# A change to a kernel

A Trainium2 kernel in Tile. Each change is traced through the code before it is run; then its result is given, and at the end why.

## The inputs

From the reference program:

~~~python
kernel_name = 'mk_recurrent_d1_jaxref_r4_34a3f0'
~~~

The reference program's inputs, by name, type and shape:

~~~text
L0_attn_x: float32 [4, 2048, 256]
L0_attn_Wq: float32 [256, 256]
L0_attn_bq: float32 [256]
L0_attn_Wk: float32 [256, 256]
L0_attn_bk: float32 [256]
L0_attn_Wv: float32 [256, 256]
L0_attn_bv: float32 [256]
L0_attn_gamma: float32 [1]
L0_ffn_w_gate: float32 [704, 256]
L0_ffn_w_up: float32 [704, 256]
L0_ffn_w_down: float32 [256, 704]
~~~

## The kernel

This version passes the check below.

~~~python
from contextlib import ExitStack
import concourse.bass as bass
import concourse.tile as tile
from concourse import mybir
from concourse.masks import make_identity
from concourse._compat import with_exitstack
F32 = mybir.dt.float32
BF16 = mybir.dt.bfloat16
F16 = mybir.dt.float16
AF = mybir.ActivationFunctionType
ALU = mybir.AluOpType
AX = mybir.AxisListType
LN_EPS = 1e-5
ATT_EPS = 1e-6
MIN_SCALE = 1e-12
BLK = 16
F16_EXPONENT = 0x7C00
DOWN = 1.0 - 3 * 2.0**-24
@with_exitstack
def kernel_body(
    ctx: ExitStack,
    tc: tile.TileContext,
    x: bass.AP,
    wq: bass.AP,
    bq: bass.AP,
    wk: bass.AP,
    bk: bass.AP,
    wv: bass.AP,
    bv: bass.AP,
    gamma: bass.AP,
    w_gate: bass.AP,
    w_up: bass.AP,
    w_down: bass.AP,
    out: bass.AP,
):
    nc = tc.nc
    B, C, L = x.shape
    FF = w_gate.shape[0]
    P = 128
    T = 2
    GT = T * P
    NG = C // GT
    N = B * NG
    KC = L // P
    NB = FF // 64
    HF = T * FF
    NIC = HF // P
    CB = P // BLK
    NS = NIC + T * L // P
    I32 = mybir.dt.int32
    U16 = mybir.dt.uint16
    ctx.enter_context(tc.manual_schedule())
    const = ctx.enter_context(tc.tile_pool(name="const", bufs=1))
    small = ctx.enter_context(tc.tile_pool(name="small", bufs=3))
    tok = ctx.enter_context(tc.tile_pool(name="tok", bufs=1))
    alg = ctx.enter_context(tc.tile_pool(name="alg", bufs=1))
    ps_tp = ctx.enter_context(tc.tile_pool(name="ps_tp", bufs=2, space=bass.MemoryType.PSUM))
    ps_gu = ctx.enter_context(tc.tile_pool(name="ps_gu", bufs=2, space=bass.MemoryType.PSUM))
    ps_od = ctx.enter_context(tc.tile_pool(name="ps_od", bufs=2, space=bass.MemoryType.PSUM))
    dram = ctx.enter_context(tc.tile_pool(name="dram", bufs=2, space=bass.MemoryType.DRAM))
    ps_at = ctx.enter_context(tc.tile_pool(name="ps_at", bufs=1, space=bass.MemoryType.PSUM))
    ps_gr = ctx.enter_context(tc.tile_pool(name="ps_gr", bufs=1, space=bass.MemoryType.PSUM))
    def group_of(t: bass.AP, n: int) -> bass.AP:
        b, g = divmod(n, NG)
        return t[b, g * GT : (g + 1) * GT, :].rearrange("(p t) d -> p t d", t=T)
    x_sb = {}
    def load_x(n: int):
        if n < N:
            xt = tok.tile([P, T, L], F32, tag="x", name=f"x_{n}", bufs=6)
            nc.sync.dma_start(xt, group_of(x, n))
            x_sb[n] = xt
    x_last = {}
    def reload_x(n: int):
        if 0 <= n < N:
            x_last[n] = tok.tile([P, T, L], F32, tag="xl", name=f"xl_{n}", bufs=3)
            nc.sync.dma_start(x_last[n], group_of(x, n))
    chunks = [(j0, min(4, NB - j0)) for j0 in range(0, NB, 4)]
    wgu_n = []
    load_x(0)
    for j0, nb in chunks:
        if j0 == 4:
            for n in range(1, 4):
                load_x(n)
        w = tok.tile([P, HF], F32, tag="h", name=f"wgu_n{j0}", bufs=4)
        rows = slice(j0 * 64, (j0 + nb) * 64)
        for p0, part, queue in ((0, w_gate, nc.scalar), (64, w_up, nc.sync)):
            queue.dma_start(
                w[p0 : p0 + 64, 0 : nb * L].rearrange("p (j k) -> p j k", k=L),
                part[rows, :].rearrange("(j p) k -> p j k", p=64),
            )
        wgu_n.append(w)
    wqk_n = const.tile([P, 2, KC, L], F32, tag="wqk_n", name="wqk_n")
    nc.sync.dma_start(wqk_n[:, 0], wq.rearrange("(t p) k -> p t k", p=P))
    nc.sync.dma_start(wqk_n[:, 1], wk.rearrange("(t p) k -> p t k", p=P))
    wv_sb = const.tile([P, KC, L + 2], F32, tag="wv", name="wv_sb")
    for i in range(2):
        o = i * (P + 1)
        nc.sync.dma_start(
            wv_sb[:, :, o : o + P], wv[:, i * P : (i + 1) * P].rearrange("(t p) k -> p t k", p=P)
        )
    bqk_col = const.tile([P, 2 * KC], F32, tag="bqk", name="bqk_col")
    nc.sync.dma_start(bqk_col[:, 0:KC], bq.rearrange("(c p) -> p c", p=P))
    nc.sync.dma_start(bqk_col[:, KC:], bk.rearrange("(c p) -> p c", p=P))
    nc.sync.dma_start(wv_sb[:, :, P], bv.rearrange("(c p) -> p c", p=P))
    gam = const.tile([P, 1], F32, tag="gam", name="gam")
    nc.sync.dma_start(gam, gamma.partition_broadcast(P))
    load_x(4)
    load_x(5)
    load_x(6)
    ident = const.tile([P, P], F32, tag="ident", name="ident")
    make_identity(nc, ident)
    nc.gpsimd.memset(wv_sb[:, :, L + 1 : L + 2], 1.0)
    xns = []
    for i in range(5):
        xn = const.tile([P, T, L + 1], F32, tag=f"xn{i}", name=f"xn{i}")
        nc.gpsimd.memset(xn[:, :, L : L + 1], 1.0)
        xns.append(xn)
    nc.scalar.activation(small.tile([P, 1], F32, tag="warm", name="warm"), ident[:, 0:1], AF.Silu)
    def largest(sc: bass.AP, src: bass.AP):
        nc.vector.tensor_reduce(
            sc, src.rearrange("p a (n k) -> p a n k", k=BLK), AX.X, ALU.max, apply_absolute_value=True
        )
    def inverse(sc: bass.AP, nm: str, turned=None) -> bass.AP:
        n = sc.shape[1]
        tag = "invw" if turned is None else "inv"
        inv = small.tile([P, NS * CB], F32, tag=tag, name=f"inv_{nm}", bufs=2)[:, 0:n]
        nc.vector.tensor_scalar(sc, sc, 1.0 / 6.0, MIN_SCALE, ALU.mult, ALU.max)
        if turned is None:
            nc.vector.reciprocal(inv, sc)
        else:
            nc.vector.reciprocal(inv.rearrange("p (g b) -> p g b", b=CB), turned)
        return inv
    def over(src: bass.AP, inv: bass.AP, F: int, kind: str, nm: str, sc=None):
        a = src.shape[1]
        most = T * L if kind == "x" else HF
        tag, bufs = {"x": ("yx", 2), "h": ("yh", 1), "w": ("hqt", 2)}[kind]
        y = tok.tile([P, most], F32, tag=tag, name=f"y_{nm}", bufs=bufs)[:, 0:F]
        nc.vector.scalar_tensor_tensor(
            y.rearrange("p (a n k) -> p a n k", a=a, k=BLK),
            src.rearrange("p a (n k) -> p a n k", k=BLK),
            DOWN,
            inv.rearrange("p (a n) -> p a n", a=a).unsqueeze(3).to_broadcast([P, a, F // a // BLK, BLK]),
            ALU.mult,
            ALU.mult,
        )
        return sc, y, F, kind, nm
    def scaled(src: bass.AP, F: int, kind: str, nm: str, multiplier=nc.vector):
        n, a = F // BLK, src.shape[1]
        most = T * L if kind == "x" else HF
        sc = small.tile([P, most // BLK], F32, tag="scx" if kind == "x" else "sch", name=f"sc_{nm}")[:, 0:n]
        largest(sc, src)
        inv = inverse(sc, nm)
        if multiplier is nc.vector:
            return over(src, inv, F, kind, nm, sc)
        nc.vector.tensor_scalar(inv, inv, DOWN, None, ALU.mult)
        y = tok.tile([P, most], F32, tag="hqt", name=f"y_{nm}", bufs=2)[:, 0:F]
        multiplier.tensor_tensor(
            y.rearrange("p (a n k) -> p a n k", a=a, k=BLK),
            src.rearrange("p a (n k) -> p a n k", k=BLK),
            inv.rearrange("p (a n) -> p a n", a=a).unsqueeze(3).to_broadcast([P, a, n // a, BLK]),
            ALU.mult,
        )
        return sc, y, F, kind, nm
    def short(state):
        sc, y, F, kind, nm = state
        most = T * L if kind == "x" else HF
        t = tok.tile([P, most], F16, tag="tx" if kind == "x" else "th", name=f"t_{nm}", bufs=2)[:, 0:F]
        upper = y.bitcast(BF16).rearrange("p (f two) -> p f two", two=2)[:, :, 1]
        nc.scalar.activation(t, upper, AF.Copy, scale=1.0 + 2.0**-9)
        return t
    def on_grid(state, t):
        sc, y, F, kind, nm = state
        most = T * L if kind == "x" else HF
        m = tok.tile([P, most], BF16, tag="mx" if kind == "x" else "mh", name=f"m_{nm}")[:, 0:F]
        nc.vector.tensor_scalar(m.bitcast(U16), t.bitcast(U16), F16_EXPONENT, None, ALU.bitwise_and)
        nc.vector.tensor_scalar(m, m.bitcast(F16), 1.0, 96.0, ALU.max, ALU.mult)
        q = t.bitcast(BF16)
        nc.vector.tensor_tensor(q, m, t, ALU.add)
        nc.vector.tensor_tensor(q, q, m, ALU.subtract)
        return q
    def rounded(state, t, multiplier=nc.vector) -> bass.AP:
        return rescaled(state, on_grid(state, t), multiplier)
    def rescaled(state, q, multiplier=nc.vector) -> bass.AP:
        sc, y, F, kind, nm = state
        multiplier.tensor_tensor(
            y.rearrange("p (n k) -> p n k", k=BLK),
            q.rearrange("p (n k) -> p n k", k=BLK),
            sc.unsqueeze(2).to_broadcast([P, F // BLK, BLK]),
            ALU.mult,
        )
        return y
    def inv_sqrt(dst: bass.AP, v: bass.AP, nm: str):
        first = inv_sqrt_first(v, nm)
        inv_sqrt_steps(dst, v, *first)
    def inv_sqrt_first(v: bass.AP, nm: str):
        shape = list(v.shape)
        y = small.tile(shape, F32, tag=f"isq_y{shape}", name=f"isq_y_{nm}")
        r = small.tile(shape, F32, tag=f"isq_r{shape}", name=f"isq_r_{nm}")
        nc.vector.tensor_scalar(y.bitcast(I32), v.bitcast(I32), 1, None, ALU.logical_shift_right)
        nc.vector.tensor_scalar(
            y.bitcast(I32), y.bitcast(I32), -1.0, float(0x5F3759DF), ALU.mult, ALU.add
        )
        return y, r
    def inv_sqrt_steps(dst: bass.AP, v: bass.AP, y: bass.AP, r: bass.AP):
        for i in range(3):
            nc.gpsimd.tensor_tensor(r, y, y, ALU.mult)
            nc.gpsimd.tensor_tensor(r, r, v, ALU.mult)
            nc.gpsimd.tensor_scalar(r, r, -0.5, 1.5, ALU.mult, ALU.add)
            nc.gpsimd.tensor_tensor(y if i < 2 else dst, y, r, ALU.mult)
    stats, xnt, xqt, hs, gates = {}, {}, {}, {}, {}
    grams, whole, ready = {}, {}, {}
    def statistics(*ns: int):
        ns = [n for n in ns if n < N]
        if not ns:
            return
        K = T * len(ns)
        mv = small.tile([P, 3 * T, 2], F32, tag="mv", name=f"mv_{ns[0]}")[:, 0:K, :]
        st = small.tile([P, 3 * T, 6], F32, tag="bn", name=f"bn_{ns[0]}", bufs=2)[:, 0:K, :]
        for i, n in enumerate(ns):
            for t in range(T):
                nc.vector.bn_stats(st[:, i * T + t, :], x_sb[n][:, t, :])
        for i in range(K):
            nc.vector.bn_aggr(mv[:, i, :], st[:, i, :])
        ve = small.tile([P, 3 * T], F32, tag="ve", name=f"ve_{ns[0]}", bufs=2)[:, 0:K]
        nc.vector.tensor_scalar(ve, mv[:, :, 1], LN_EPS, None, ALU.add)
        return ns, mv, ve, inv_sqrt_first(ve, f"ln{ns[0]}")
    def deviations(state):
        if state is None:
            return
        ns, mv, ve, first = state
        K = T * len(ns)
        rstd = small.tile([P, 3 * T], F32, tag="rstd", name=f"rstd_{ns[0]}")[:, 0:K]
        shift = small.tile([P, 3 * T], F32, tag="shift", name=f"shift_{ns[0]}")[:, 0:K]
        nc.gpsimd.tensor_scalar(shift, mv[:, :, 0], -1.0, None, ALU.mult)
        inv_sqrt_steps(rstd, ve, *first)
        nc.gpsimd.tensor_tensor(shift, shift, rstd, ALU.mult)
        for i, n in enumerate(ns):
            part = slice(i * T, (i + 1) * T)
            stats[n] = rstd[:, part], shift[:, part]
    def normalize(n: int):
        if n >= N:
            return
        rstd, shift = stats.pop(n)
        for t in range(T):
            nc.scalar.activation(
                xns[n % len(xns)][:, t, 0:L],
                x_sb[n][:, t, :],
                AF.Identity,
                scale=rstd[:, t : t + 1],
                bias=shift[:, t : t + 1],
            )
    def evict(dst: bass.AP, src: bass.AP):
        nc.scalar.copy(dst, src)
    def gram_step(n: int):
        if n >= N:
            return
        b, g = divmod(n, NG)
        if g == 0:
            grams[b] = ps_gr.tile([P, 512], F32, tag="gram", name=f"gram_{b}")
        xn = xns[n % len(xns)]
        for t in range(T):
            for c, o in ((0, 0), (1, L + 1)):
                nc.tensor.matmul(
                    grams[b][:, o : o + L + 1 - c * P],
                    xn[:, t, c * P : (c + 1) * P],
                    xn[:, t, c * P : L + 1],
                    start=(g == 0 and t == 0 and c == 0),
                    stop=(g == NG - 1 and t == T - 1),
                    skip_group_check=True,
                )
    def turn_xn(n: int):
        if n >= N:
            return
        xn = xns[n % len(xns)]
        tp = ps_tp.tile([P, 512], F32, tag="tp", name=f"tp_xn{n}")
        for c in range(KC):
            for t in range(T):
                o = c * GT + t * P
                nc.tensor.transpose(tp[:, o : o + P], xn[:, t, c * P : (c + 1) * P], ident)
        xt = tok.tile([P, KC, GT], F32, tag="xnt", name=f"xnt_{n}", bufs=11)
        evict(xt.rearrange("p c t -> p (c t)"), tp)
        xnt[n] = xt
    def tokens(n: int) -> bass.AP:
        return xns[n % len(xns)][:, :, 0:L]
    def scale_x(n: int):
        return scaled(tokens(n), T * L, "x", f"x{n}")
    def xqt_tile(n: int):
        xqt[n] = tok.tile([P, T, KC, P], F32, tag="xqt", name=f"xqt_{n}", bufs=2)
        return xqt[n].rearrange("p t c k -> p (t c k)")
    def turn_xq(n: int, xq: bass.AP):
        tp = ps_tp.tile([P, 512], F32, tag="tp", name=f"tp_xq{n}")
        for o in range(0, T * L, P):
            nc.tensor.transpose(tp[:, o : o + P], xq[:, o : o + P], ident)
        evict(xqt_tile(n), tp)
    scales, spread_sc, turned = {}, {}, {}
    def scale_h(n: int, m: int = N):
        ng = NS if m < N else NIC
        scales[n] = small.tile([P, NS * CB], F32, tag="scs", name=f"scs_{n}", bufs=2)[:, 0 : ng * CB]
        sc = scales[n].rearrange("p (b g) -> p g b", b=CB)
        src = hs.pop(n).rearrange("p (t f) -> p t f", t=T)
        largest(sc[:, 0:NIC, :], src)
        if m < N:
            largest(sc[:, NIC:, :], tokens(m))
        inv = inverse(scales[n], f"h{n}", sc)
        inv_x[n] = inv[:, NIC * CB :]
        return over(src, inv[:, 0 : NIC * CB], HF, "h", f"h{n}")
    inv_x = {}
    def scale_x_of(n: int, h: int):
        return over(tokens(n), inv_x.pop(h), T * L, "x", f"x{n}")
    def turn_scales(key):
        sc = scales.pop(key)
        n = sc.shape[1]
        tp = ps_tp.tile([P, 512], F32, tag="tp", name=f"tp_sc{key}")
        nc.tensor.transpose(tp[0:n, 0:P], sc, ident)
        st = small.tile([P, P], F32, tag="sct", name=f"sct_{key}", bufs=2)
        evict(st[0:n, :], tp[0:n, 0:P])
        there = dram.tile([NS * CB, P], F32, tag="there", name=f"there_{key}")
        nc.sync.dma_start(there[0:n, :], st[0:n, :])
        se = tok.tile([P, NS * P], F32, tag="se", name=f"se_{key}", bufs=2)[:, 0 : n * BLK]
        nc.sync.dma_start(
            se,
            there[0:n, :]
            .rearrange("(b g) t -> b (g t)", b=CB)
            .unsqueeze(1)
            .to_broadcast([CB, BLK, n * BLK]),
        )
        se = se.rearrange("p (g t) -> p g t", t=P)
        spread_sc[key] = se
    def turn_q(kind: str, n: int, q: bass.AP):
        F = q.shape[1]
        qt = tok.tile([P, F // P, P], BF16, tag=f"qt{kind}", name=f"qt_{kind}{n}", bufs=2 if kind == "h" else 1)
        nc.sync.dma_start_transpose(qt, q)
        turned[kind, n] = qt
    def rescale_x(n: int, key: int):
        nc.vector.tensor_tensor(
            xqt_tile(n),
            turned.pop(("x", n)).rearrange("p g t -> p (g t)"),
            spread_sc[key][:, NIC:, :].rearrange("p g t -> p (g t)"),
            ALU.mult,
        )
    def rescale_h(n: int):
        ht = tok.tile([P, HF], F32, tag="hqt", name=f"hqt_{n}", bufs=2)
        hqt[n] = ht.rearrange("p (g t) -> p g t", t=P)
        nc.vector.tensor_tensor(
            ht,
            turned.pop(("h", n)).rearrange("p g t -> p (g t)"),
            spread_sc[n][:, 0:NIC, :].rearrange("p g t -> p (g t)"),
            ALU.mult,
        )
    def gate_up(n: int, t: int, j0: int, nb: int):
        if n not in hs:
            hs[n] = tok.tile([P, HF], F32, tag="h", name=f"h_{n}", bufs=4)
        gu = ps_gu.tile([P, 512], F32, tag="gu", name=f"gu_{n}_{t}_{j0}")
        for c in range(KC):
            nc.tensor.matmul(
                gu[:, : nb * P],
                xqt[n][:, t, c, :],
                wgu[:, c, j0 * P : (j0 + nb) * P],
                start=(c == 0),
                stop=(c == KC - 1),
            )
        pair = gu[:, : nb * P].rearrange("p (j s f) -> p j s f", s=2, f=64)
        si = tok.tile([P, 4, 64], F32, tag="si", name=f"si_{n}_{t}_{j0}", bufs=3)
        nc.scalar.activation(si[:, :nb, :], pair[:, :, 0, :], AF.Silu)
        up = tok.tile([P, 4, 64], F32, tag="up", name=f"up_{n}_{t}_{j0}", bufs=3)
        nc.scalar.copy(up[:, :nb, :], pair[:, :, 1, :])
        o = t * FF + j0 * 64
        nc.gpsimd.tensor_tensor(
            hs[n][:, o : o + nb * 64],
            si[:, :nb, :].rearrange("p j f -> p (j f)"),
            up[:, :nb, :].rearrange("p j f -> p (j f)"),
            ALU.mult,
        )
    hqt = {}
    def down(n: int):
        od = ps_od.tile([P, T, L], F32, tag="od", name=f"dn_{n}")
        half = NIC // T
        for t in range(T):
            for i in range(half + 1):
                nc.tensor.matmul(
                    od[:, t, :],
                    hqt[n][:, t * half + i, :],
                    wdt[:, t * (half + 1) + i, :],
                    start=(i == 0),
                    stop=(i == half),
                )
        hqt.pop(n)
        return od
    def gate_of(n: int, od):
        gate = tok.tile([P, T, L], F32, tag="gate", name=f"gate_{n}", bufs=7)
        nc.scalar.activation(gate, od, AF.Silu)
        gates[n] = gate
    zero = alg.tile([P, 512], BF16, tag="zero", name="zero")
    nc.gpsimd.memset(zero, 0.0)
    def open_bank(pool, tag: str):
        od = pool.tile([P, 512], F32, tag=tag, name=f"zero_{tag}")
        nc.tensor.matmul(od, zero[:, 0:P], zero, start=True, stop=True)
    def preset(n: int, pool=ps_at, tag: str = "at"):
        m_b = whole[n // NG][1]
        ready[n] = pool.tile([P, T, L], F32, tag=tag, name=f"at_{n}")
        nc.scalar.copy(ready[n], m_b.unsqueeze(1).to_broadcast([P, T, L]))
    def attend(n: int):
        M = whole[n // NG][0]
        xt = xnt.pop(n)
        for t in range(T):
            for c in range(KC):
                nc.tensor.matmul(
                    ready[n][:, t, :],
                    xt[:, c, t * P : (t + 1) * P],
                    M[:, c, :],
                    start=False,
                    stop=(c == KC - 1),
                    skip_group_check=True,
                )
    def gated(n: int, od):
        nc.vector.tensor_tensor(gates[n], gates[n], od, ALU.mult)
    def finish(n: int, adder):
        if n < 0:
            return
        gate = gates.pop(n)
        adder.tensor_tensor(gate, gate, x_last.pop(n), ALU.add)
        to_store.append((n, gate))
    to_store = []
    def store():
        while to_store:
            n, gate = to_store.pop()
            nc.sync.dma_start(group_of(out, n), gate)
    def spread_rows(dst: bass.AP, t: bass.AP, nm: str):
        ps = ps_tp.tile([P, 512], F32, tag="tp", name=f"pb_{nm}")
        for c in range(KC):
            nc.tensor.transpose(
                ps[:, c * P : (c + 1) * P], t[:, c : c + 1].to_broadcast([P, P]), ident
            )
        evict(dst, ps[:, 0:L])
    def attention(b: int):
        gram = grams[b]
        S = alg.tile([P, KC, L + 1], F32, tag="S", name=f"S_{b}")
        evict(S[:, 0, :], gram[:, 0 : L + 1])
        evict(S[:, 1, P : L + 1], gram[:, L + 1 : L + 2 + P])
        yield
        yield
        yield
        ps = ps_tp.tile([P, 512], F32, tag="tp", name=f"pS_{b}")
        nc.tensor.transpose(ps[:, 0:P], S[:, 0, P:L], ident)
        evict(S[:, 1, 0:P], ps[:, 0:P])
        u_b = alg.tile([P, L], F32, tag="row", name=f"ub_{b}", bufs=2)
        spread_rows(u_b, S[:, :, L], f"u{b}")
        n2 = small.tile([P, 2 * KC], F32, tag="n2", name=f"n2_{b}", bufs=1)
        ru = small.tile([P, 2 * KC], F32, tag="ru", name=f"ru_{b}", bufs=1)
        Q = alg.tile([P, KC, L], F32, tag="Q", name=f"Q_{b}")
        yield
        yield
        xs = []
        for i, (pool, tag) in enumerate(
            ((ps_od, "od"), (ps_tp, "tp"), (ps_tp, "tp"), (ps_od, "od"))
        ):
            ps = pool.tile([P, 512], F32, tag=tag, name=f"px_{b}_{i}")
            for k in range(KC):
                nc.tensor.matmul(
                    ps[:, 0 : L + 1],
                    wqkt[:, k, i * P : (i + 1) * P],
                    S[:, k, :],
                    start=(k == 0),
                    stop=(k == KC - 1),
                )
            xs.append(ps)
        yield
        yield
        yield
        for i, ps in enumerate(xs):
            s, t = divmod(i, KC)
            prod = alg.tile([P, L], F32, tag="prod", name=f"prod_{b}_{i}")
            nc.vector.scalar_tensor_tensor(
                prod,
                ps[:, 0:L],
                1.0,
                wqk_n[:, s, t, :],
                ALU.mult,
                ALU.mult,
                accum_out=n2[:, i : i + 1],
            )
            nc.vector.tensor_copy(ru[:, i : i + 1], ps[:, L : L + 1])
            if s == 0:
                nc.vector.scalar_tensor_tensor(
                    Q[:, t, :], u_b, bqk_col[:, i : i + 1], ps[:, 0:L], ALU.mult, ALU.add
                )
        yield
        r = small.tile([P, 2 * KC], F32, tag="r", name=f"r_{b}", bufs=1)
        nc.vector.tensor_tensor(r, ru, nb_col, ALU.add)
        nc.vector.tensor_tensor(ru, ru, r, ALU.add)
        nc.vector.tensor_tensor(ru, ru, bqk_col, ALU.mult)
        nc.vector.tensor_tensor(n2, n2, ru, ALU.add)
        inv = small.tile([P, 2 * KC], F32, tag="invn", name=f"inv_{b}", bufs=1)
        inv_sqrt(inv, n2, f"n{b}")
        nc.gpsimd.tensor_tensor(r, r, inv, ALU.mult)
        yield
        yield
        yield
        yield
        for t in range(KC):
            nc.vector.tensor_scalar(Q[:, t, :], Q[:, t, :], inv[:, t : t + 1], None, ALU.mult)
        yield
        ps = ps_tp.tile([P, KC, L], F32, tag="tp", name=f"pq_{b}")
        for k in range(KC):
            for t in range(KC):
                nc.tensor.transpose(
                    ps[:, k, t * P : (t + 1) * P], Q[:, t, k * P : (k + 1) * P], ident
                )
        R = alg.tile([P, KC, L], F32, tag="S", name=f"R_{b}")
        evict(R, ps)
        yield
        yield
        r_b = alg.tile([P, L], F32, tag="row", name=f"rb_{b}", bufs=2)
        spread_rows(r_b, r[:, 0:KC], f"r{b}")
        ps = ps_od.tile([P, KC, L], F32, tag="od", name=f"pa_{b}")
        for c in range(KC):
            j = slice(L + c * P, L + (c + 1) * P)
            for k in range(KC):
                nc.tensor.matmul(
                    ps[:, c, :], wqkt[:, k, j], R[:, k, :], start=(k == 0), stop=(k == KC - 1)
                )
        yield
        yield
        yield
        G1 = alg.tile([P, KC, L], F32, tag="G1", name=f"G1_{b}")
        for c in range(KC):
            i = KC + c
            nc.vector.scalar_tensor_tensor(
                G1[:, c, :], r_b, bqk_col[:, i : i + 1], ps[:, c, :], ALU.mult, ALU.add
            )
            nc.vector.tensor_scalar(
                G1[:, c, :], G1[:, c, :], inv[:, i : i + 1], 1.0, ALU.mult, ALU.add
            )
        pts = []
        for t in range(KC):
            ps = ps_tp.tile([P, 512], F32, tag="tp", name=f"pm_{b}_{t}")
            for k in range(KC):
                nc.tensor.matmul(
                    ps[:, 0 : L + 2],
                    G1[:, k, t * P : (t + 1) * P],
                    wv_sb[:, k, :],
                    start=(k == 0),
                    stop=(k == KC - 1),
                )
            pts.append(ps)
        yield
        yield
        yield
        tg = small.tile([P, KC], F32, tag="tg", name=f"tg_{b}", bufs=1)
        for t, ps in enumerate(pts):
            nc.vector.scalar_tensor_tensor(
                tg[:, t : t + 1], r[:, t : t + 1], ATT_EPS, ps[:, L + 1 : L + 2], ALU.mult, ALU.add
            )
        nc.vector.reciprocal(tg, tg)
        nc.vector.tensor_scalar(tg, tg, gam, None, ALU.mult)
        MT = alg.tile([P, KC, L + 1], F32, tag="Q", name=f"MT_{b}")
        for t, ps in enumerate(pts):
            d = slice(t * (P + 1), t * (P + 1) + P)
            rest = slice(0, P + 1) if t else slice(P, L + 1)
            nc.vector.scalar_tensor_tensor(
                MT[:, t, d], ps[:, d], tg[:, t : t + 1], ident, ALU.mult, ALU.add
            )
            nc.vector.tensor_scalar(MT[:, t, rest], ps[:, rest], tg[:, t : t + 1], None, ALU.mult)
        yield
        ps = ps_tp.tile([P, KC, L], F32, tag="tp", name=f"pM_{b}")
        for k in range(KC):
            o = k * (P + 1)
            for t in range(KC):
                nc.tensor.transpose(ps[:, k, t * P : (t + 1) * P], MT[:, t, o : o + P], ident)
        M = alg.tile([P, KC, L], F32, tag="M", name=f"M_{b}", bufs=2)
        evict(M, ps)
        m_b = alg.tile([P, L], F32, tag="mrow", name=f"mb_{b}", bufs=2)
        spread_rows(m_b, MT[:, :, P], f"m{b}")
        whole[b] = M, m_b
    wgu = const.tile([P, KC, NB * P], F32, tag="wgu", name="wgu")
    def scale_gu(i: int, multiplier):
        nb = chunks[i][1]
        return scaled(wgu_n[i][:, 0 : nb * L].unsqueeze(1), nb * L, "w", f"gu{i}", multiplier)
    def turn_gu(i: int, wz):
        j0, nb = chunks[i]
        for c in range(KC):
            tp = ps_tp.tile([P, 512], F32, tag="tp", name=f"tp_gu{j0}_{c}")
            for j in range(nb):
                nc.tensor.transpose(
                    tp[:, j * P : (j + 1) * P], wz[:, j * L + c * P : j * L + (c + 1) * P], ident
                )
            evict(wgu[:, c, j0 * P : (j0 + nb) * P], tp[:, : nb * P])
    wdt = const.tile([P, NIC + 1, L], F32, tag="wdt", name="wdt")
    def turn_d(wdz):
        half = NIC // T
        H = P // 2
        ends = small.tile([P, KC, P], F32, tag="ends", name="ends", bufs=1)
        w3 = wdz.rearrange("p (t f) -> p t f", t=KC)
        nc.scalar.copy(ends[:, :, 0:H], w3[:, :, FF - H : FF])
        nc.scalar.copy(ends[:, :, H:P], w3[:, :, 0:H])
        nc.gpsimd.memset(wdt[H:P, half, :], 0.0)
        nc.gpsimd.memset(wdt[0:H, half + 1, :], 0.0)
        for i in range(0, NIC - 1, 2):
            tp = ps_tp.tile([P, 512], F32, tag="tp", name=f"tp_d{i}")
            at = [i + k if i + k < half else i + k + 2 for k in range(2)]
            for k in range(2):
                f0 = at[k] * P if at[k] < half else (at[k] - half - 2) * P + H
                for t in range(KC):
                    nc.tensor.transpose(
                        tp[:, k * L + t * P : k * L + (t + 1) * P], w3[:, t, f0 : f0 + P], ident
                    )
            for k in range(2):
                evict(wdt[:, at[k], :], tp[:, k * L : (k + 1) * L])
        tp = ps_tp.tile([P, 512], F32, tag="tp", name="tp_d")
        for t in range(KC):
            nc.tensor.transpose(tp[:, t * P : (t + 1) * P], ends[:, t, :], ident)
        evict(wdt[0:H, half, :], tp[0:H, 0:L])
        evict(wdt[H:P, half + 1, :], tp[H:P, 0:L])
    wqkt = const.tile([P, KC, 2 * L], F32, tag="wqkt", name="wqkt")
    def turn_qk():
        for c in range(KC):
            tp = ps_tp.tile([P, 512], F32, tag="tp", name=f"tp_qk{c}")
            for s in range(2):
                for t in range(KC):
                    o = s * L + t * P
                    nc.tensor.transpose(
                        tp[:, o : o + P], wqk_n[:, s, t, c * P : (c + 1) * P], ident
                    )
            evict(wqkt[:, c, :], tp)
    nb_col = const.tile([P, 2 * KC], F32, tag="nb", name="nb_col")
    def spread_biases():
        nc.gpsimd.tensor_scalar(nb_col, bqk_col, float(C), None, ALU.mult)
    def pieces(n: int, i: int):
        for t in range(T):
            gate_up(n, t, *chunks[i])
    open_bank(ps_at, "at")
    deviations(statistics(0))
    w0 = scale_gu(0, nc.vector)
    normalize(0)
    tw = short(w0)
    deviations(statistics(1, 2, 3))
    s_x = scale_x(0)
    tx = short(s_x)
    gram_step(0)
    turn_xn(0)
    wz = rounded(w0, tw)
    normalize(1)
    xz = rounded(s_x, tx)
    turn_gu(0, wz)
    turn_xq(0, xz)
    w1 = scale_gu(1, nc.gpsimd)
    pieces(0, 0)
    gram_step(1)
    normalize(2)
    s_x = scale_x(1)
    tx = short(s_x)
    tw = short(w1)
    w2 = scale_gu(2, nc.gpsimd)
    turn_xn(1)
    gram_step(2)
    turn_xn(2)
    normalize(3)
    wz = rounded(w1, tw)
    tw = short(w2)
    turn_gu(1, wz)
    turn_xq(1, rounded(s_x, tx))
    moments = statistics(4, 5, 6)
    pieces(0, 1)
    deviations(moments)
    gram_step(3)
    turn_xn(3)
    wz = rounded(w2, tw)
    pieces(1, 0)
    turn_gu(2, wz)
    s_x = scale_x(2)
    normalize(4)
    tx = short(s_x)
    pieces(1, 1)
    wd_n = tok.tile([P, NS * P], F32, tag="se", name="wd_n", bufs=2)[:, 0:HF]
    nc.sync.dma_start(
        wd_n.rearrange("p (t i) -> p t i", t=KC), w_down.rearrange("(t p) i -> p t i", p=P)
    )
    load_x(7)
    load_x(8)
    xz = rounded(s_x, tx)
    s_x = scale_x(3)
    tx = short(s_x)
    pieces(0, 2)
    turn_xq(2, xz)
    pieces(1, 2)
    xz = rounded(s_x, tx)
    s_x = scale_x(4)
    tx = short(s_x)
    pieces(2, 0)
    turn_xq(3, xz)
    turn_qk()
    wd = scaled(wd_n.unsqueeze(1), HF, "w", "d")
    pieces(2, 1)
    turn_xq(4, rounded(s_x, tx))
    h_state = scale_h(0)
    pieces(2, 2)
    th = short(h_state)
    spread_biases()
    att = None
    def turn():
        if att:
            next(att, None)
    def close(f: int, adder):
        if f in ready:
            gated(f, ready.pop(f))
            finish(f, adder)
    for s in range(2, N - 1):
        load_x(s + 7)
        reload_x(s - 7)
        more_x = s + 3 < N
        now = [s - 1] if s < N - 3 else [s - 1, s] if s == N - 3 else [s]
        before = [s - 2] if s < N - 2 else [s - 2, s - 1]
        work = []
        def take(h: int):
            work.append((h, scale_h(h, s + 3)))
        if s == 2:
            gram_step(4)
            turn_scales(0)
            turn_q("h", 0, on_grid(h_state, th))
            normalize(5)
            pieces(3, 0)
            pieces(3, 1)
            turn_xn(4)
            pieces(3, 2)
            gram_step(5)
            take(1)
            ths = [short(h_state) for h, h_state in work]
        else:
            pieces(s + 1, 0)
            gram_step(s + 3)
            pieces(s + 1, 1)
            if more_x and (s + 3) % NG == NG - 1:
                att = attention((s + 3) // NG)
            turn()
            take(now[0])
            if s == 3:
                pieces(s + 1, 2)
                turn_d(wdz)
            if s < N - 2:
                ths = [short(h_state) for h, h_state in work]
            if s > 3:
                pieces(s + 1, 2)
        if s % 2:
            deviations(moments)
        turn()
        close(s - 8, nc.gpsimd)
        for h in now[1:]:
            take(h)
            ths.append(short(work[-1][1]))
        if more_x:
            s_x = scale_x_of(s + 3, now[0])
            tx = short(s_x)
        if 4 < s + 2 < N:
            rescale_x(s + 2, s - 2)
        if s == N - 3:
            rescale_h(before.pop())
        turn_xn(s + 3)
        turn()
        if s >= 7:
            preset(s - 7)
        if s >= 3:
            od = down(s - 3)
        for h in now:
            turn_scales(h)
        turn()
        if s >= 3:
            gate_of(s - 3, od)
        if s >= 7:
            attend(s - 7)
        turn()
        if s == N - 2:
            ths = [short(h_state) for h, h_state in work]
            turn()
            rescale_h(before[0])
        for (h, h_state), th in zip(work, ths):
            turn_q("h", h, on_grid(h_state, th))
        if s < N - 2:
            turn()
        if more_x:
            turn_q("x", s + 3, on_grid(s_x, tx))
        if s == 2:
            wdz = rounded(wd, short(wd))
        if s < N - 2:
            for h in before:
                rescale_h(h)
        store()
        normalize(s + 4)
        if s % 2 == 0:
            moments = statistics(s + 5, s + 6)
        turn()
    n = N - 1
    f = n - 7
    turn()
    turn()
    od = down(n - 3)
    while next(att, att) is not att:
        pass
    gate_of(n - 3, od)
    rescale_h(n - 2)
    close(f - 1, nc.gpsimd)
    h_state = scale_h(n)
    store()
    banks = (ps_at, "at"), (ps_gr, "gram"), (ps_gu, "gu"), (ps_gu, "gu")
    for bank in banks[1:]:
        open_bank(*bank)
    reload_x(f)
    reload_x(f + 1)
    for i in range(f + 2, N):
        x_last[i] = x_sb[i]
    for i in range(3):
        preset(f + i, *banks[i])
    th = short(h_state)
    preset(f + 3, *banks[3])
    od = down(n - 2)
    turn_scales(n)
    gate_of(n - 2, od)
    turn_q("h", n, on_grid(h_state, th))
    rescale_h(n - 1)
    for i in range(4):
        attend(f + i)
        close(f + i, nc.gpsimd)
        store()
        preset(f + i + 4, *banks[i])
    od = down(n - 1)
    rescale_h(n)
    gate_of(n - 1, od)
    for i in (4, 5):
        attend(f + i)
        close(f + i, nc.gpsimd)
    store()
    od = down(n)
    gate_of(n, od)
    attend(n - 1)
    close(n - 1, nc.gpsimd)
    store()
    attend(n)
    at, gate, x_n = ready.pop(n), gates.pop(n), x_last.pop(n)
    for t in range(T):
        nc.vector.tensor_tensor(gate[:, t, :], gate[:, t, :], at[:, t, :], ALU.mult)
        nc.vector.tensor_tensor(gate[:, t, :], gate[:, t, :], x_n[:, t, :], ALU.add)
        nc.sync.dma_start(group_of(out, n)[:, t, :], gate[:, t, :])
_INS = [
    'L0_attn_x',
    'L0_attn_Wq',
    'L0_attn_bq',
    'L0_attn_Wk',
    'L0_attn_bk',
    'L0_attn_Wv',
    'L0_attn_bv',
    'L0_attn_gamma',
    'L0_ffn_w_gate',
    'L0_ffn_w_up',
    'L0_ffn_w_down',
]
_OUTS = [((4, 2048, 256), 'float32')]
def kernel(**inputs):
    import numpy as _np
    import concourse.bacc as _bacc
    import concourse.tile as _tile
    from concourse import mybir as _mybir
    from concourse.bass_utils import run_bass_kernel_spmd as _run
    nc = _bacc.Bacc("TRN2", target_bir_lowering=False, num_devices=1)
    arrays, args = {}, []
    for name in _INS:
        a = _np.ascontiguousarray(inputs[name])
        arrays[f"in_{name}_dram"] = a
        args.append(nc.dram_tensor(f"in_{name}_dram", a.shape, _mybir.dt.from_np(a.dtype), kind="ExternalInput").ap())
    for i, (shape, dtype) in enumerate(_OUTS):
        dt = _mybir.dt.from_np(_np.dtype(dtype))
        args.append(nc.dram_tensor(f"out_{i}_dram", shape, dt, kind="ExternalOutput").ap())
    with _tile.TileContext(nc) as tc:
        kernel_body(tc, *args)
    r = _run(nc, [arrays], core_ids=[0])
    got = tuple(r.results[0][f"out_{i}_dram"] for i in range(len(_OUTS)))
    return got[0]
~~~

## The check

Each version is built for the chip and then run in the instruction-level simulator with its race detector on. The run must end, and the outputs must be finite and agree with the reference within bounds. A version can fail by a data race, a semaphore race, a deadlock, NaN or inf, wrong values, a read of memory that it has not written, or a refusal by the build. The simulator fills memory that was never written with NaN and refuses most reads of bytes that still belong to an earlier tile. Tile gives a tile its slot at its first write; tiles of one tag take their slots in the order in which the code first writes them, while other ready work may be reordered; a deadlock over slots is found when the kernel is built.

## Change 1, to the kernel above

~~~diff
--- before.py
+++ after.py
@@ -78,17 +78,15 @@
     wgu_n = []
     load_x(0)
     for j0, nb in chunks:
-        if j0 == 4:
-            for n in range(1, 4):
-                load_x(n)
         w = tok.tile([P, HF], F32, tag="h", name=f"wgu_n{j0}", bufs=4)
         rows = slice(j0 * 64, (j0 + nb) * 64)
-        for p0, part, queue in ((0, w_gate, nc.scalar), (64, w_up, nc.sync)):
+        for p0, part, queue in ((0, w_gate, nc.sync if j0 else nc.scalar), (64, w_up, nc.sync)):
             queue.dma_start(
                 w[p0 : p0 + 64, 0 : nb * L].rearrange("p (j k) -> p j k", k=L),
                 part[rows, :].rearrange("(j p) k -> p j k", p=64),
             )
         wgu_n.append(w)
+        load_x(len(wgu_n))
     wqk_n = const.tile([P, 2, KC, L], F32, tag="wqk_n", name="wqk_n")
     nc.sync.dma_start(wqk_n[:, 0], wq.rearrange("(t p) k -> p t k", p=P))
     nc.sync.dma_start(wqk_n[:, 1], wk.rearrange("(t p) k -> p t k", p=P))
@@ -633,7 +631,7 @@
     w0 = scale_gu(0, nc.vector)
     normalize(0)
     tw = short(w0)
-    deviations(statistics(1, 2, 3))
+    deviations(statistics(1))
     s_x = scale_x(0)
     tx = short(s_x)
     gram_step(0)
@@ -643,54 +641,56 @@
     xz = rounded(s_x, tx)
     turn_gu(0, wz)
     turn_xq(0, xz)
-    w1 = scale_gu(1, nc.gpsimd)
-    pieces(0, 0)
-    gram_step(1)
-    normalize(2)
     s_x = scale_x(1)
     tx = short(s_x)
+    moments = statistics(2, 3)
+    gram_step(1)
+    turn_xn(1)
+    w1 = scale_gu(1, nc.gpsimd)
+    xz = rounded(s_x, tx)
+    deviations(moments)
     tw = short(w1)
+    pieces(0, 0)
+    turn_xq(1, xz)
+    normalize(2)
     w2 = scale_gu(2, nc.gpsimd)
-    turn_xn(1)
+    wz = rounded(w1, tw)
+    tw = short(w2)
+    pieces(1, 0)
+    s_x = scale_x(2)
+    tx = short(s_x)
+    normalize(3)
+    turn_gu(1, wz)
     gram_step(2)
     turn_xn(2)
-    normalize(3)
-    wz = rounded(w1, tw)
-    tw = short(w2)
-    turn_gu(1, wz)
-    turn_xq(1, rounded(s_x, tx))
-    moments = statistics(4, 5, 6)
+    wz = rounded(w2, tw)
     pieces(0, 1)
-    deviations(moments)
+    turn_xq(2, rounded(s_x, tx))
     gram_step(3)
     turn_xn(3)
-    wz = rounded(w2, tw)
-    pieces(1, 0)
+    pieces(1, 1)
     turn_gu(2, wz)
-    s_x = scale_x(2)
-    normalize(4)
+    load_x(7)
+    s_x = scale_x(3)
     tx = short(s_x)
-    pieces(1, 1)
+    pieces(2, 0)
+    moments = statistics(4, 5, 6)
+    pieces(2, 1)
     wd_n = tok.tile([P, NS * P], F32, tag="se", name="wd_n", bufs=2)[:, 0:HF]
     nc.sync.dma_start(
         wd_n.rearrange("p (t i) -> p t i", t=KC), w_down.rearrange("(t p) i -> p t i", p=P)
     )
-    load_x(7)
     load_x(8)
     xz = rounded(s_x, tx)
-    s_x = scale_x(3)
-    tx = short(s_x)
+    deviations(moments)
+    normalize(4)
     pieces(0, 2)
-    turn_xq(2, xz)
+    turn_xq(3, xz)
     pieces(1, 2)
-    xz = rounded(s_x, tx)
     s_x = scale_x(4)
     tx = short(s_x)
-    pieces(2, 0)
-    turn_xq(3, xz)
     turn_qk()
     wd = scaled(wd_n.unsqueeze(1), HF, "w", "d")
-    pieces(2, 1)
     turn_xq(4, rounded(s_x, tx))
     h_state = scale_h(0)
     pieces(2, 2)
~~~

### Trace

1. The hunks, in order.
 - Hunk 1 moves the x loads 1..3 from before chunk j0=4 to one after each chunk, and moves the gate halves of chunks j0>0 to `nc.sync`. It touches tag `x` (6 slots), tag `h` (4 slots) and the DMA queues.
 - Hunk 2 shortens `statistics(1, 2, 3)` to `statistics(1)`. It touches the small tags `mv`, `bn`, `ve`, `rstd`, `shift` and `isq_*`.
 - Hunk 3 reorders the prologue: `scale_gu`, `scale_x`, `pieces`, `turn_xq`, `gram_step`, `turn_xn`, `normalize`, `load_x(7)`. It adds `statistics(2, 3)` and touches `xqt` (2 slots), `tp` (2), `gu` (2), `hqt` (2), `yx` (2), `tx`/`th` (2) and `xns`.

2. Sizes. x is (4, 2048, 256), so L=256, KC=2, NG=8 and N=32. The code calls pieces 0, 1 and 2, and `turn_d` cuts FF into full 128-blocks plus a 64 end. That gives three chunks, so NB is 9 or 11. The exact FF does not matter below.

3. Does the loop still load every x tile once? `load_x(len(wgu_n))` runs after each append with 1, 2, 3, and 4, 5, 6 follow. The set is 0..6, as before. x_0..x_5 fill six slots and x_6 needs x_0's slot, whose readers are `statistics(0)` and `normalize(0)`. Those need only x_0's load, which precedes x_6 on the queue. Closed by `load_x(0)` standing before the loop.

4. Is the moved weight DMA legal? It is a plain F32 copy from DRAM to SBUF, and the Trainium skill's page on DMA lists SP as an HWDGE issuer for plain copies. The gate half goes to partitions 0..63 and the up half to 64..127, which are disjoint. Tile makes the waits for the readers. Closed.

5. Statistics. The states are now (0), (1), (2,3), (4,5,6), then (7,8) in the loop. `mv` has three slots, so (4,5,6) takes that of (0), read by `deviations` of (0) long before. `ve` has two: (2,3) takes (0)'s, and (4,5,6) takes (1)'s, each already consumed by an earlier `deviations`. `rstd` and `shift` have three: (4,5,6) reuses (0), whose last reader is `normalize(0)`.
 The shapes [128,2], [128,4] and [128,6] were all in use before, so no tag is added. `moments` is consumed by `deviations(moments)` before it is reassigned to (4,5,6). `stats[1]`, `stats[2]`, `stats[3]` and `stats[4]` exist before their `normalize`. Closed.

6. xn order. `normalize(1)` precedes `scale_x(1)`, `normalize(2)` precedes `scale_x(2)`, `normalize(3)` precedes `gram_step(3)`, and `normalize(4)` precedes `scale_x(4)`. Each of xn0..xn4 is a separate buffer, and `normalize(5)`, the first reuse, is in the s=2 trip after all readers of group 0. Gram steps still run 0, 1, 2, 3 with the `start` flag only on group 0. Closed.

7. Weight staging. `y_gu0`, `y_gu1` and `y_gu2` share two `hqt` slots; `y_gu2` needs `turn_gu(0, wz)` finished, and that stands earlier. `th` and `tw` cycle with each `rounded` before the second reuse. In tag `h`, h_0 takes the fourth slot and h_1 the slot of wgu_n0, whose readers are in `scale_gu(0)`. For wgu, `turn_gu(1, wz)` precedes `pieces(0, 1)` and `turn_gu(2, wz)` precedes `pieces(0, 2)`. Closed.

8. xqt, two slots: `tag="xqt", name=f"xqt_{n}", bufs=2`. In the prologue the first write of xqt_n is the evict in `turn_xq(n)`; its readers are the matmuls in `gate_up`, `xqt[n][:, t, c, :]`. Every group needs pieces (n,0), (n,1) and (n,2).
 The new order, keeping only these calls, is:
 turn_xq(0); turn_xq(1) after pieces(0,0); pieces(1,0); pieces(0,1); `turn_xq(2, rounded(s_x, tx))`; pieces(1,1); pieces(2,0); pieces(2,1); pieces(0,2); turn_xq(3); pieces(1,2).
 When xqt_2 wants its first write, xqt_0 and xqt_1 hold both slots. xqt_0 still has a reader ahead in `pieces(0, 2)`, and xqt_1 has `pieces(1, 1)` and `pieces(1, 2)`.
 The old order ran `pieces(0, 2)` before `turn_xq(2, xz)` and `pieces(1, 2)` before `turn_xq(3, xz)`, so each slot had no readers left. That property is lost here.

9. Can a different schedule escape? Suppose the evict into xqt_2 is postponed while other ready work goes on. To free a slot, either xqt_0 needs the matmuls of `pieces(0, 2)` or xqt_1 needs those of `pieces(1, 2)`.
 Those matmuls first write gu tiles `gu_0_0_8` and so on. Tag `gu` tiles are first written in code order, and in the code `pieces(2, 0)` and `pieces(2, 1)` come before `pieces(0, 2)`. So `gu_2_0_0` must be written before `gu_0_0_8`.
 But `gu_2_0_0` is written by a matmul whose stationary operand is `xqt[2][:, 0, c, :]`, which needs xqt_2 written. The cycle is:
 xqt_2's write waits for xqt_0's release; that waits for `gu_0_0_8`; that comes after `gu_2_0_0`; that waits for xqt_2's write.
 The route through xqt_1 is the same, since `pieces(1, 2)` is later still. No reordering of ready work breaks it.

10. In plain program order the stall is met even earlier. ScalarE is strict FIFO by the Trainium skill's page on TensorE. Its xqt_2 evict stands ahead of the evicts in `turn_gu(2, wz)`, which write the chunk-2 columns of `wgu` that `pieces(0, 2)` reads. So ScalarE waits on a TensorE matmul that itself waits on ScalarE. This is the same failure, without the need for the gu argument.

11. Could the stall instead be an overwrite giving wrong values? No: a slot is handed over only after the release that depends on all accessors of the old tile. The reader in `pieces(0, 2)` belongs to xqt_0, so the hand-over is withheld rather than done early.

12. Remaining places. `load_x(7)` needs x_1, finished at `normalize(1)`; `load_x(8)` needs x_2, finished at `normalize(2)`. `wd_n` takes the first `se` slot. `scale_x(4)` and `turn_xq(4, ...)` follow `pieces(2, 1)`; xqt_4 takes xqt_2's slot, yet `pieces(2, 2)` stands after `turn_xq(4, ...)`. In the old code that pair stood in the same order, with xqt_2 and xqt_3 holding both slots and the next readers `pieces(2, 2)` and `pieces(3, 0)`.

13. Step 12's last fact disagrees with step 8's rule, and has to be resolved. In the old code xqt_4's evict also precedes `pieces(2, 2)` in the text, and that version passes. There the gu order is harmless: the next gu tiles after `pieces(2, 1)` are those of `pieces(2, 2)`, which need only xqt_2 and chunk 2 of `wgu`, both already written, and none needs xqt_4. So the evict can be deferred past `pieces(2, 2)` under the stated reordering, and no cycle exists. This weakens step 10, since strict program order is evidently not imposed. Step 9 does not use program order and stands: gu tiles of group 2 lie between xqt_2's write and `pieces(0, 2)`.

14. Weighing. Loads, statistics, xn order and weight staging close. The one fault is the slot cycle between tags `xqt` and `gu`: `turn_xq(2, ...)` and two group-2 pieces now precede `pieces(0, 2)` with only two xqt slots. It holds under any reordering that keeps first writes of a tag in code order, so a deadlock over slots found at build is the forecast.

Verdict before the run: it deadlocks (chance of passing: 4 in 100).

### Result

The version deadlocked.

~~~text
DeadlockException: Deadlock detected!
Tile xqt_2_462 (needed by I-463, InstTensorCopy from kernel.py::251) is waiting for a slot of tag 'xqt' of pool 'tok' (bufs=2); all of that tag's slots are held by xqt_0_266, xqt_1_358.
Tile tp_gu8_0_491 (needed by I-492, InstMatmult from kernel.py::582) is waiting for a slot of tag 'tp' of pool 'ps_tp' (bufs=2); all of that tag's slots are held by tp_xn3_468, tp_xq2_457.
If the tiles on a line above must be live at the same time, raise bufs= for their tag or give some of them another tag.
  line 871, in kernel: with _tile.TileContext(nc) as tc:
~~~

## Trying a fix

Step 8 found it: `xqt_2_462`, at I-463, waits while `xqt_0_266` and `xqt_1_358` hold both slots. The `tp` line follows: `tp_gu8_0_491` needs a bank behind that blocked evict. Both old groups need chunk 2 first; reordering supplies it without another 2 KiB buffer.

~~~diff
--- before.py
+++ after.py
@@ -666,5 +666,5 @@
     wz = rounded(w2, tw)
     pieces(0, 1)
-    turn_xq(2, rounded(s_x, tx))
+    xz = rounded(s_x, tx)
     gram_step(3)
     turn_xn(3)
@@ -674,7 +674,8 @@
     s_x = scale_x(3)
     tx = short(s_x)
-    pieces(2, 0)
+    pieces(0, 2)
+    turn_xq(2, xz)
     moments = statistics(4, 5, 6)
-    pieces(2, 1)
+    pieces(1, 2)
     wd_n = tok.tile([P, NS * P], F32, tag="se", name="wd_n", bufs=2)[:, 0:HF]
     nc.sync.dma_start(
@@ -685,7 +686,7 @@
     deviations(moments)
     normalize(4)
-    pieces(0, 2)
+    pieces(2, 0)
     turn_xq(3, xz)
-    pieces(1, 2)
+    pieces(2, 1)
     s_x = scale_x(4)
     tx = short(s_x)
~~~

Now `pieces(0, 2)` precedes xqt_2 and `pieces(1, 2)` precedes xqt_3. `turn_gu(2, wz)` precedes both. y_x2 and y_x3 fill the two `yx` slots, and y_x2 is turned before `scale_x(4)`. xqt_4 still precedes `pieces(2, 2)`, as in the passing kernel; its two matmul outputs fit the two `gu` slots. SBUF is unchanged. A hidden fault elsewhere in the reordered prologue is the remaining risk, and a small one. Chance of passing: 91 in 100.

The patched version passed the check.

The run confirms that the new order builds and agrees with the reference in the simulator; the patched version was not run on a chip. The patch cures the fault by order alone, with no added buffer. It gives up one part of the change: turning group 2 and issuing `pieces(2, 0)` and `pieces(2, 1)` ahead of the chunk-2 pieces. No run tested the moved calls singly, so the need for each move is not proven.

## Why change 1 failed

Each `xqt` tile keeps its slot until the last `gate_up` matmul on it, so a third tile may be written only where the matmuls of one older group's three pieces can all finish without that write. `bufs=2` sets the count. The kernel before the change issued `turn_gu(2, wz)` and `pieces(0, 2)` before `turn_xq(2, xz)`, and `pieces(1, 2)` before `turn_xq(3, xz)`, which protected both reuses.

The change put `turn_xq(2, ...)` ahead of `turn_gu(2, wz)`. The ScalarE evict into xqt_2 is blocked, so `tp_xq2` keeps its bank. The evict of `tp_xn3` stands behind it on ScalarE, so that bank stays held too. TensorE then has no bank for `tp_gu8_0`, which stands before the `pieces(0, 2)` that would let xqt_0 go.

On a chip. The build stops while the instructions are being ordered, so no program exists and nothing reaches a chip.

The trace in hindsight. The cause was reached: step 8 decided it, and step 10 gave the loop through `turn_gu(2, wz)`, without naming the `tp` slots.

Step 13 is false in "strict program order is evidently not imposed". The old `turn_xq(4, ...)` needs no deferral: the two gu tiles of `pieces(2, 2)` fit the two `gu` slots freed by earlier evicts, so TensorE can finish with xqt_2 while ScalarE waits. Its "This weakens step 10" falls with it: step 10's wait is the one the message fits. The patched version keeps that order for xqt_4 and passes.

Step 14's "slot cycle between tags `xqt` and `gu`" is not what was reported: the message names `xqt` and `tp`. Step 9's gu cycle follows from the first-write rule, but the message does not show it.

The name tp_gu8_0 settles that a third chunk starts at 8.

To carry over. When a change moves a tile's first write earlier, count the tag's live tiles there and follow the older tiles' remaining readers through every operand and PSUM slot they need, looking for one that waits on that same write or stands behind it on its engine.
